# A change to a kernel

A Trainium2 kernel in raw Bass. Each change is traced through the code before it is run; then its result is given, and at the end why.

## The inputs

From the reference program:

~~~python
kernel_name = 'mk_recurrent_d1_jaxref_r4_e15d0d'
_drawn_inputs = setup_inputs
def setup_inputs(seed: int=0):
    np.random.seed(seed)
    _w = jnp.asarray
    def _L0_attn_setup():
        import jax, jax.numpy as jnp
        import numpy as np
        import math
        N_EMBD = 256
        N_HEAD = 16
        HEAD_DIM = N_EMBD // N_HEAD
        BLOCK_SIZE = 512
        ROPE_BASE = 10000.0
        B, T = (4, 512)
        def _rope_cache(n_pos):
            theta = 1.0 / ROPE_BASE ** (jnp.arange(0, HEAD_DIM, 2, dtype=jnp.float32) / HEAD_DIM)
            idx_theta = jnp.arange(n_pos, dtype=jnp.float32)[:, None] * theta[None, :]
            return (jnp.cos(idx_theta), jnp.sin(idx_theta))
        def _apply_rope(x):
            cos, sin = _rope_cache(x.shape[1])
            cos = cos[None, :, None, :]
            sin = sin[None, :, None, :]
            xs = x.reshape(*x.shape[:-1], HEAD_DIM // 2, 2)
            x0, x1 = (xs[..., 0], xs[..., 1])
            out = jnp.stack([x0 * cos - x1 * sin, x1 * cos + x0 * sin], axis=-1)
            return out.reshape(x.shape)
        key = jax.random.key(seed)
        ks = jax.random.split(key, 5)
        x = jax.random.normal(ks[0], (B, T, N_EMBD), dtype=jnp.float32)
        s1 = 1.0 / math.sqrt(N_EMBD)
        W_attn = jax.random.uniform(ks[1], (N_EMBD, 3 * N_EMBD), jnp.float32, -s1, s1)
        b_attn = jax.random.uniform(ks[2], (3 * N_EMBD,), jnp.float32, -s1, s1)
        W_proj = jax.random.uniform(ks[3], (N_EMBD, N_EMBD), jnp.float32, -s1, s1)
        b_proj = jax.random.uniform(ks[4], (N_EMBD,), jnp.float32, -s1, s1)
        return {'x': x, 'W_attn': W_attn, 'b_attn': b_attn, 'W_proj': W_proj, 'b_proj': b_proj}
    _L0_attn_in = _L0_attn_setup()
    def _L0_ffn_setup():
        import jax, jax.numpy as jnp
        import numpy as np
        DIM = 256
        HIDDEN = 768
        SCALE = 1.0 / 127.0
        def _dequant(w_int, dtype):
            return w_int.astype(dtype) * jnp.asarray(SCALE, dtype)
        key = jax.random.key(seed)
        k_x, k_g, k_u, k_d = jax.random.split(key, 4)
        x = jax.random.normal(k_x, (4, 512, DIM), dtype=jnp.float32)
        w_gate = jax.random.randint(k_g, (HIDDEN, DIM), -127, 128, dtype=jnp.int32)
        w_up = jax.random.randint(k_u, (HIDDEN, DIM), -127, 128, dtype=jnp.int32)
        w_down = jax.random.randint(k_d, (DIM, HIDDEN), -127, 128, dtype=jnp.int32)
        return {'x': x, 'w_gate': w_gate, 'w_up': w_up, 'w_down': w_down}
    _L0_ffn_in = _L0_ffn_setup()
    _d = {'L0_attn_x': _L0_attn_in['x'], 'L0_attn_W_attn': _L0_attn_in['W_attn'], 'L0_attn_b_attn': _L0_attn_in['b_attn'], 'L0_attn_W_proj': _L0_attn_in['W_proj'], 'L0_attn_b_proj': _L0_attn_in['b_proj'], 'L0_ffn_w_gate': _L0_ffn_in['w_gate'], 'L0_ffn_w_up': _L0_ffn_in['w_up'], 'L0_ffn_w_down': _L0_ffn_in['w_down']}
    _x0 = _d['L0_attn_x']
    _d['L0_attn_x'] = jax.random.normal(jax.random.fold_in(jax.random.key(seed), 1), (8, 1024, 256), dtype=_x0.dtype)
    del _x0
    return _d
def setup_inputs(seed=0):
    import zlib
    import numpy as np
    out = dict(_drawn_inputs(seed))
    spreads = {}
    factors = {}
    for name, (base, spread) in spreads.items():
        noise = np.random.default_rng([zlib.crc32(name.encode()), seed]).standard_normal(out[name].shape)
        drawn = base * np.exp(spread * noise) if base else spread * noise
        out[name] = jnp.asarray(drawn.astype(out[name].dtype))
    for name, factor in factors.items():
        out[name] = (out[name] * factor).astype(out[name].dtype)
    return out
~~~

## The kernel

This version passes the check below. Parts that the changes do not touch are left out, as marked.

~~~python
import numpy as np
import concourse.bass as bass
from concourse import mybir
from contextlib import ExitStack
B, T, C, H, D, HID = 8, 1024, 256, 16, 16, 768
P = 128
TT = T // P
GROUPS, GH = 4, 4
STEPS = 12
CH = 512
PARTS = 6
MROW = PARTS * D
LEAD = 16
NST, NMX, NP = 3, 2, 2 * GH
Q_PART = (0, 0, 1, 0, 1, 2)
K_PART = (0, 1, 0, 2, 1, 0)
XS = 2048.0
QSCALE = 1.0 / 127.0
EPS = 1e-5
NEG = -3.0e38
BLOCKS = [(0, k) for k in range(4)] + [(1, k) for k in range(8)]
def width(n):
    qc, kb = BLOCKS[n]
    return (qc + 1) * CH - max(qc * CH, kb * P)
def is_diag(n):
    qc, kb = BLOCKS[n]
    return kb >= 4 * qc
def pieces(s):
    if s < 4:
        return [(j, s, 0, P * (s + 1), True) for j in range(GH)]
    t, sub = 4 + (s - 4) // 2, (s - 4) % 2
    out = []
    for j in (2 * sub, 2 * sub + 1):
        out += [(j, t, 0, CH, False), (j, t, CH, P * (t - 3), True)]
    return out
TASKS = {
    (0, 1): [("QK", 1, 0, 0)],
    (0, 2): [("YT", 3, 1), ("QK", 1, 0, 1)],
    (0, 3): [("QK", 1, 1, 0), ("QK", 1, 1, 1)],
    (0, 4): [("FIN_T", 0), ("FIN_T", 1)],
    (0, 5): [("FIN_P", 0), ("FIN_T", 2)],
    (0, 6): [("YT", 0, 0), ("FIN_P", 1), ("FIN_O", 0)],
    (0, 7): [("FIN_T", 3), ("FIN_P", 2), ("FIN_O", 1)],
    (0, 8): [("MT", 1), ("FIN_P", 3), ("FIN_O", 2)],
    (0, 9): [("FIN_O", 3), ("UP", 0, 0)],
    (0, 10): [("V", 1, 0), ("UP", 0, 1)],
    (0, 11): [("V", 1, 1), ("UP", 0, 2)],
    (1, 0): [("UP", 0, 3)],
    (1, 1): [("UP", 0, 4)],
    (1, 2): [("YT", 0, 1), ("UP", 0, 5)],
    (1, 3): [("LNS", 0), ("DN", 0, 0), ("DN", 0, 1)],
    (1, 4): [("LNS", 1), ("UP", 1, 0)],
    (1, 5): [("LNS", 2), ("UP", 1, 1)],
    (1, 6): [("LNS", 3), ("YT", 1, 0), ("UP", 1, 2)],
    (1, 7): [("LNR",), ("UP", 1, 3)],
    (1, 8): [("LNA", 0), ("MT", 2), ("UP", 1, 4)],
    (1, 9): [("LNA", 1), ("UP", 1, 5)],
    (1, 10): [("LNA", 2)],
    (1, 11): [("LNA", 3), ("DN", 1, 0), ("DN", 1, 1)],
    (2, 0): [("TX", 0, 0), ("TX", 1, 0), ("TX", 0, 1), ("TX", 1, 1)],
    (2, 1): [("QK", 0, 0, 0), ("QK", 0, 0, 1)],
    (2, 2): [("YT", 1, 1), ("QK", 0, 1, 0)],
    (2, 3): [("QK", 0, 1, 1)],
    (2, 6): [("YT", 2, 0)],
    (2, 8): [("MT", 3)],
    (2, 9): [("V", 0, 0)],
    (2, 10): [("V", 0, 1)],
    (3, 2): [("YT", 2, 1)],
    (3, 6): [("YT", 3, 0)],
    (3, 8): [("MT", 0)],
}
PRO = ([("LNS", p) for p in range(4)] + [("LNR",)] + [("LNA", p) for p in range(4)]
       + [("TX", 0, 0), ("TX", 1, 0), ("TX", 0, 1), ("TX", 1, 1)]
       + [("QK", 0, 0, 0), ("QK", 0, 0, 1), ("QK", 0, 1, 0), ("QK", 0, 1, 1), ("V", 0, 0), ("V", 0, 1)]
       + [("MT", 0)])
EPI = ([("YT", 3, 1), ("FIN_T", 0), ("FIN_T", 1)]
       + [("FIN_P", 0), ("FIN_T", 2), ("FIN_P", 1), ("FIN_O", 0), ("FIN_T", 3), ("FIN_P", 2), ("FIN_O", 1)]
       + [("FIN_P", 3), ("FIN_O", 2), ("FIN_O", 3)])
def of_next(task):
    return task[0] in ("LNS", "LNR", "LNA", "TX") or task[:2] in (("QK", 0), ("V", 0)) or task == ("MT", 0)
def of_last(g, task):
    return task[0].startswith("FIN") or (g == 0 and task == ("YT", 3, 1))
def tasks_at(kind, g, n):
    return [t for t in TASKS.get((g, n), [])
            if not (kind == "first" and of_last(g, t)) and not (kind == "last" and of_next(t))]
ORDER = {"pro": PRO, "epi": EPI}
for _kind in ("first", "mid", "last"):
    ORDER[_kind] = [t for g in range(GROUPS) for n in range(STEPS) for t in tasks_at(_kind, g, n)]
class Tally:
    def __init__(self, events):
        self.seen = {k: [e for t in ORDER[k] for e in events(k, t)] for k in ORDER}
        n = {k: len(v) for k, v in self.seen.items()}
        self.base = {"pro": 0, "first": n["pro"], "mid": n["pro"] + n["first"]}
        self.each = n["mid"]
        self.base["last"] = self.base["mid"] + (B - 2) * self.each
        self.base["epi"] = self.base["last"] + n["last"]
    def at(self, kind, i, event):
        k = self.base[kind] + self.seen[kind].index(event) + 1
        return k + (i - 1) * self.each if kind == "mid" else k
def bank_uses():
    of = {}
    for kind in ("pro", "mid", "epi"):
        n = 0
        for t in ORDER[kind]:
            names = {"UP": ("gate", "up"), "LNS": (), "LNR": (), "LNA": (), "FIN_O": ()}.get(t[0], ("",))
            for name in names:
                of[kind, t, name] = n % 2
                n += 1
    for kind in ("first", "last"):
        of.update({(kind, t, name): b for (k, t, name), b in of.items() if k == "mid" and t in ORDER[kind]})
    return of
BANK = bank_uses()
FFN_SCALE = 0.5 * QSCALE ** 3 / XS ** 2
NEWTON = 3
LN_EACH = 2 * TT + 3 + 3 * NEWTON
USES = [Tally(lambda k, t, b=b: [(t, name) for name in ("", "gate", "up") if BANK.get((k, t, name)) == b])
        for b in range(2)]
BY = {name: Tally(lambda k, t, name=name: [t] if t[0] in name.split("+") else [])
      for name in ("TX", "QK", "UP+DN", "LNA", "YT", "FIN_P", "FIN_O", "MT")}
def tanh_before(kind, i, task):
    seen = BY["UP+DN"].seen[kind]
    k = seen.index(task) - 2
    if k >= 0:
        return kind, i, seen[k]
    return None if kind == "first" else ("mid", i - 1, seen[k])
def th_buffer(kind, task):
    return BY["UP+DN"].seen[kind].index(task) % 2
def ln_number(kind, i):
    return 0 if kind == "pro" else i + 1
def diag_count(i, g, n):
    return 2 * GH * (GROUPS * i + g) + (n if n < 4 else n - 4) + 1
def wait(eng, sem, count):
    if isinstance(count, int) and count <= 0:
        return
    eng.wait_ge(sem, count)
def stand(eng, sem):
    eng.sem_inc(sem, 1)
def build_program(nc, x, w_attn, b_attn, w_proj, b_proj, w_gate_t, w_up_t, w_down_t, rope_cos, rope_sin, out):
    fp32, bf16, fp16, i32 = mybir.dt.float32, mybir.dt.bfloat16, mybir.dt.float16, mybir.dt.int32
    ALU, ACT, AX = mybir.AluOpType, mybir.ActivationFunctionType, mybir.AxisListType
    parts_dram = nc.dram_tensor("parts_scratch", (2, 2, 3, P, T), bf16).ap()
    mrow_dram = nc.dram_tensor("maxima_scratch", (GROUPS, 3 * GH, T), bf16).ap()
    bias_dram = nc.dram_tensor("bias_scratch", (1, 2 * C), fp32).ap()
    x_tiles = x.rearrange("b (t p) c -> b p t c", p=P)
    out_tiles = out.rearrange("b (t p) c -> b p t c", p=P)
    with ExitStack() as ctx:
        def sb(name, shape, dt):
            return ctx.enter_context(nc.sbuf_tensor(name, shape, dt))
        def sem(name):
            return ctx.enter_context(nc.semaphore(name))
# ... lines 151 to 197 left out
        st = ctx.enter_context(nc.psum_tensor("st", [P, NST, CH], fp32))
        mx = ctx.enter_context(nc.psum_tensor("mx", [P, NMX, CH], fp32))
        acc = ctx.enter_context(nc.psum_tensor("acc", [P, CH], fp32))
        tb = ctx.enter_context(nc.psum_tensor("tb", [P, 2, CH], fp32))
# ... lines 202 to 238 left out
        def bank(kind, task, name=""):
            return BANK[kind, task, name]
        def use(kind, i, task, name=""):
            return USES[bank(kind, task, name)].at(kind, i, (task, name))
        def wait_ready(eng, kind, i, task, name=""):
            eng.wait_ge(task_ready[bank(kind, task, name)], use(kind, i, task, name))
        def wait_done(eng, kind, i, task, name=""):
            eng.wait_ge(task_free[bank(kind, task, name)], use(kind, i, task, name))
        def last_of_previous(kind, i):
            return kind, i, ("YT", 3, 1)
        def run(engine, body, prologue, epilogue):
            prologue()
            body("first", 0)
            with engine.Fori(1, B - 1) as i:
                body("mid", i)
            body("last", B - 1)
            epilogue()
        def max_steps(kind, i, g, n):
            ahead = STEPS * g + n + LEAD
            du, s = divmod(ahead, STEPS)
            if kind == "last" and du >= GROUPS:
                return None
            return 4 * i + du, du % GROUPS, s
# ... lines 262 to 268 left out
        def _(sp):
            def load_stack(i, g, unit):
                hf = g // 2
                sp.wait_ge(parts_out, 32 * (2 * i + hf + 1))
                stand(sp, sp_stand)
                wait(sp, st_ready, STEPS * GH * (unit - GROUPS + 1))
                for stack, part_of, which in ((q_st, Q_PART, 0), (k_st, K_PART, 1)):
                    for s in range(PARTS):
                        src = parts_dram[hf, which, part_of[s], 64 * (g % 2):64 * (g % 2) + 64, :]
                        sp.dma_start(stack[D * s:D * s + D, g, :, :],
                                     src.rearrange("(j d) n -> d j n", d=D)).then_inc(stack_in[g], 16)
            def store_parts(kind, i, hf):
                for which in range(2):
                    sp.wait_ge(qk_third, BY["QK"].at(kind, i, ("QK", hf, which, 1)))
                    sp.dma_start(parts_dram[hf, which].rearrange("a p n -> p a n"),
                                 parts[:, which, :, :]).then_inc(parts_out, 16)
            def load_x(i):
                stand(sp, sp_stand)
                sp.dma_start(xn, batch(x_tiles, i)).then_inc(x_in, 16)
            def batch(tiles, i):
                if isinstance(i, int):
                    return tiles[i]
                return tiles[bass.ds(i, 1)].rearrange("b p t c -> p (b t) c")
            def store_maxima(kind, i, g):
                wait_done(sp, kind, i, ("MT", g))
                sp.dma_start(mrow_dram[g], mT[:, :]).then_inc(mrow_out, 16)
                sp.wait_ge(mrow_out, 16 * BY["MT"].at(kind, i, ("MT", g)))
                sp.dma_start(q_st[MROW:MROW + 3, g, :, :],
                             mrow_dram[g].rearrange("(a j) n -> a j n", a=3)).then_inc(mrow_in[g], 16)
            def load_xo(kind, i, tp):
                buf = tp % 2
                wait(sp, o_out[buf], 16 * (2 * i + tp // 2))
                stand(sp, sp_stand)
                sp.dma_start(xo[:, buf, :, :], batch(x_tiles, i)[:, 2 * tp:2 * tp + 2, :]).then_inc(xo_in[buf], 16)
            def store_out(kind, i, tp, done_of):
                buf = tp % 2
                sp.wait_ge(o_ready, BY["FIN_O"].at(kind, i, ("FIN_O", tp)))
                stand(sp, sp_stand)
                sp.dma_start(batch(out_tiles, done_of)[:, 2 * tp:2 * tp + 2, :], xo[:, buf, :, :])\
                    .then_inc(o_out[buf], 16)
            def task(kind, i, g, t):
                if t == ("QK", 1, 1, 1):
                    store_parts(kind, i, 1)
                    load_stack(i, 2, 4 * i + 2)
                    load_stack(i, 3, 4 * i + 3)
                    if kind != "last":
                        load_x(i + 1)
                if t == ("QK", 0, 1, 1):
                    store_parts(kind, i, 0)
                    load_stack(i + 1, 0, 4 * i + 4)
                    load_stack(i + 1, 1, 4 * i + 5)
                if t[0] == "MT":
                    store_maxima(kind, i, t[1])
                if t[0] == "FIN_T" and t[1] < 2:
                    load_xo(kind, i - 1, t[1])
                if t[0] == "FIN_O":
                    store_out(kind, i, t[1], i - 1)
                    if t[1] < 2:
                        load_xo(kind, i - 1, t[1] + 2)
            def prologue():
                load_x(0)
                sp.dma_start(w_qkv[:, :, :], w_attn.rearrange("(k p) n -> p k n", p=P)).then_inc(w_in["attn"], 16)
                sp.dma_start(cosb, rope_cos.rearrange("p (a n) -> p a n", a=2)).then_inc(w_in["rope"], 16)
                sp.dma_start(sinb, rope_sin.rearrange("p (a n) -> p a n", a=2)).then_inc(w_in["rope"], 16)
                sp.dma_start(b_row[:, :], b_attn[:, 0:2 * C]).then_inc(w_in["bias"], 16)
                sp.wait_ge(w_ready, 2)
                sp.dma_start(bias_dram, b_row[:, :]).then_inc(b_back, 16)
# ... lines 336 to 338 left out
                sp.dma_start(b_v[:, :], b_attn[:, 2 * C:3 * C].broadcast_to([P, C])).then_inc(w_in["rest"], 16)
                sp.dma_start(b_pr[:, :], b_proj.broadcast_to([P, C])).then_inc(w_in["rest"], 16)
                sp.dma_start(w_pr[:, :, :], w_proj.rearrange("(k p) n -> p k n", p=P)).then_inc(w_in["proj"], 16)
                sp.dma_start(w_raw["gate"], w_gate_t.rearrange("(k p) n -> p k n", p=P)).then_inc(w_in["gate"], 16)
                sp.dma_start(w_raw["up"], w_up_t.rearrange("(k p) n -> p k n", p=P)).then_inc(w_in["up"], 16)
                sp.dma_start(w_raw["down"], w_down_t.rearrange("(k p) n -> p k n", p=P)).then_inc(w_in["down"], 16)
                store_parts("pro", 0, 0)
                load_stack(0, 0, 0)
                load_stack(0, 1, 1)
                store_maxima("pro", 0, 0)
            def body(kind, i):
                for g in range(GROUPS):
                    for n in range(STEPS):
                        for t in tasks_at(kind, g, n):
                            task(kind, i, g, t)
            def epilogue():
                for t in EPI:
                    task("epi", B, 0, t)
                for buf in range(2):
                    sp.wait_ge(o_out[buf], 16 * 2 * B)
            run(sp, body, prologue, epilogue)
        @block.tensor
        def _(pe):
            def take(kind, i, task, name=""):
                b = bank(kind, task, name)
                wait(pe, task_free[b], use(kind, i, task, name) - 1)
                return tb[:, b, :], task_ready[b]
            def scores(i, g, n, j):
                qc, kb = BLOCKS[n]
                w = width(n)
                index = STEPS * GH * (4 * i + g) + GH * n + j
                wait(pe, exp_done, index - NST + 1)
                if n == 0 and j == 0:
                    pe.wait_ge(mrow_in[g], 16 * (i + 1))
                q0 = (qc + 1) * CH - w
                nc.tensor.matmul(st[:, (GH * n + j) % NST, 0:w], k_st[0:MROW + 3, g, j, kb * P:(kb + 1) * P],
                                 q_st[0:MROW + 3, g, j, q0:q0 + w], start=True, stop=True).then_inc(st_ready, 1)
            def max_piece(unit, g, s, c, i_next):
                j, t, k0, w, _ = pieces(s)[c]
                if s == 0 and c == 0:
                    pe.wait_ge(stack_in[g], 16 * 2 * PARTS * (i_next + 1))
                index = (STEPS * unit + s) * GH + c
                wait(pe, mx_done, index - NMX + 1)
                nc.tensor.matmul(mx[:, c % NMX, 0:w], q_st[0:MROW, g, j, t * P:(t + 1) * P],
                                 k_st[0:MROW, g, j, k0:k0 + w], start=True, stop=True).then_inc(mx_ready, 1)
            def values(i, g, n):
                qc, kb = BLOCKS[n]
                w = width(n)
                if is_diag(n):
                    pe.wait_ge(tri_done, diag_count(i, g, n))
                else:
                    pe.wait_ge(exp_done, GH * (STEPS * (4 * i + g) + n + 1))
                if kb == 0:
                    wait(pe, acc_out, 2 * (4 * i + g) + qc)
                for j in range(GH):
                    mm = nc.tensor.matmul(acc[32 * j:32 * j + D + 1, CH - w:CH], v_pad[:, kb, GH * g + j, :],
                                          pexp[:, GH * (n % 2) + j, 0:w],
                                          start=kb == 0, stop=kb == 4 * qc + 3)
                mm.then_inc(pv_done, 1)
            def task(kind, i, g, t):
                if t[0] == "TX":
                    _, kt, c = t
                    pe.wait_ge(xn_ready, BY["LNA"].at(kind, i, ("LNA", 2 * c + 1)))
                    dst, ready = take(kind, i, t)
                    for tt in range(4):
# ... lines 404 to 406 left out
                if t[0] == "QK":
                    _, hf, which, c = t
                    if hf == 0 and which == 0 and c == 0:
                        pe.wait_ge(xT_ready, BY["TX"].at(kind, i, ("TX", 1, 1)))
                    dst, ready = take(kind, i, t)
                    col = which * C + hf * P
# ... lines 413 to 436 left out
                if t[0] == "DN":
                    _, c, tp = t
                    if tp == 0:
                        wait_done(pe, kind, i, ("UP", c, HID // P - 1), "up")
                    dst, ready = take(kind, i, t)
                    for t2 in range(2):
# ... lines 443 to 456 left out
                if t[0] == "FIN_T":
                    _, tp = t
                    if tp == 0:
                        wait_done(pe, kind, i, ("YT", 3, 1))
                    dst, ready = take(kind, i, t)
                    for kt in range(2):
# ... lines 463 to 466 left out
                if t[0] == "FIN_P":
                    _, tp = t
                    wait_done(pe, kind, i, ("FIN_T", tp))
                    dst, ready = take(kind, i, t)
                    for t2 in range(2):
# ... lines 472 to 475 left out
                    mm.then_inc(ready, 1)
                if t[0] == "MT":
                    pe.wait_ge(mp_chain, 5 * BY["MT"].at(kind, i, t))
                    dst, ready = take(kind, i, t)
                    for tt in range(TT):
# ... lines 481 to 483 left out
            def prologue():
                pe.wait_ge(const_ready, 3)
                for t in PRO[:-1]:
                    if t == ("QK", 0, 0, 0):
                        pe.wait_ge(w_ready, 1)
                    task("pro", 0, 0, t)
                for ahead in range(LEAD):
                    unit, s = divmod(ahead, STEPS)
                    for c in range(GH):
                        max_piece(unit, unit, s, c, 0)
                    if ahead == STEPS:
                        task("pro", 0, 0, ("MT", 0))
                pe.wait_ge(w_ready, 5)
                pe.wait_ge(w_in["proj"], 16)
                for tq in range(2):
                    wait_done(pe, "pro", 0, ("V", 0, tq))
            def body(kind, i):
                for g in range(GROUPS):
                    for n in range(STEPS):
                        ahead = max_steps(kind, i, g, n)
                        i_next = i + (STEPS * g + n + LEAD) // (STEPS * GROUPS)
                        if ahead:
                            unit, mg, s = ahead
                        for half in range(2):
                            for j in (2 * half, 2 * half + 1):
                                scores(i, g, n, j)
                            if half == 1:
                                if (g, n) != (0, 0):
                                    values(i, *divmod(STEPS * g + n - 1, STEPS))
                                elif kind != "first":
                                    values(i - 1, GROUPS - 1, STEPS - 1)
                            if ahead:
                                for c in (2 * half, 2 * half + 1):
                                    max_piece(unit, mg, s, c, i_next)
                        for t in tasks_at(kind, g, n):
                            task(kind, i, g, t)
            def epilogue():
                values(B - 1, GROUPS - 1, STEPS - 1)
                for t in EPI:
                    task("epi", B, 0, t)
            run(pe, body, prologue, epilogue)
        @block.scalar
        def _(act):
            def exps(i, g, n):
                w = width(n)
                for j in range(GH):
                    index = STEPS * GH * (4 * i + g) + GH * n + j
                    if j == 0:
                        wait(act, pv_done, STEPS * (4 * i + g) + n - 1)
                    act.wait_ge(st_ready, index + 1)
                    nc.scalar.activation(pexp[:, GH * (n % 2) + j, 0:w], st[:, (GH * n + j) % NST, 0:w], ACT.Exp,
                                         scale=1.0 / np.sqrt(D)).then_inc(exp_done, 1)
            def copy_acc(i, g, qc):
                act.wait_ge(pv_done, STEPS * (4 * i + g) + (4 if qc == 0 else STEPS))
                nc.scalar.activation(yT[:, qc, :], acc[:, :], ACT.Copy).then_inc(acc_out, 1)
            def task(kind, i, g, t):
                if t[0] == "TX":
                    _, kt, c = t
                    wait_ready(act, kind, i, t)
                    src = tb[:, bank(kind, t), :]
                    nc.scalar.activation(xnT[:, kt, c * CH:(c + 1) * CH], src, ACT.Copy)
                    nc.scalar.activation(xh[:, kt, c * CH:(c + 1) * CH], src, ACT.Copy, scale=XS)\
                        .then_inc(xT_ready, 1)
                if t[0] == "QK":
                    _, hf, which, c = t
                    k = BY["QK"].at(kind, i, t)
                    src = tb[:, bank(kind, t), :]
                    bias = b_qk[:, 2 * which + hf:2 * which + hf + 1]
                    wait_ready(act, kind, i, t)
                    wait(act, qk_rest, k - 2)
                    nc.scalar.activation(qkf[:, c, :], src, ACT.Identity, bias=bias)
                    if kind != "pro":
                        act.wait_ge(parts_out, 32 * (2 * i + 2 - hf))
                    nc.scalar.activation(parts[:, which, 0, c * CH:(c + 1) * CH], src, ACT.Identity, bias=bias)\
                        .then_inc(task_free[bank(kind, t)], 1)
                if t[0] == "UP":
                    _, c, m = t
                    wait_ready(act, kind, i, t, "gate")
                    wait_th(kind, i, t)
                    nc.scalar.activation(th[:, th_buffer(kind, t), :], tb[:, bank(kind, t, "gate"), :],
                                         ACT.Tanh, scale=0.5 * QSCALE / XS).then_inc(th_ready, 1)
                if t[0] == "DN":
                    wait_ready(act, kind, i, t)
                    wait_th(kind, i, t)
                    nc.scalar.activation(th[:, th_buffer(kind, t), :], tb[:, bank(kind, t), :],
                                         ACT.Tanh, scale=0.5 * FFN_SCALE).then_inc(th_ready, 1)
                if t[0] == "FIN_T":
                    _, tp = t
                    wait_ready(act, kind, i, t)
                    b = bank(kind, t)
                    nc.scalar.activation(ynT[:, tp % 2, :, :], tb[:, b, :].rearrange("p (k n) -> p k n", k=2),
                                         ACT.Copy).then_inc(task_free[b], 1)
                if t[0] == "MT":
                    k = BY["MT"].at(kind, i, t)
                    b = bank(kind, t)
                    wait_ready(act, kind, i, t)
                    wait(act, mrow_out, 16 * (k - 1))
                    nc.scalar.activation(mT[:, :], tb[0:3 * GH, b, :].bitcast(bf16), ACT.Copy)\
                        .then_inc(task_free[b], 1)
            def wait_th(kind, i, t):
                before = tanh_before(kind, i, t)
                if before:
                    wait_done(act, *before, "gate" if before[2][0] == "UP" else "")
            def prologue():
                act.wait_ge(b_back, 32)
                for t in PRO:
                    task("pro", 0, 0, t)
            def body(kind, i):
                for g in range(GROUPS):
                    for n in range(STEPS):
                        if n == 0 and (g > 0 or kind != "first"):
                            exps(i, g, n)
                            copy_acc(i if g else i - 1, (g - 1) % GROUPS, 1)
                        else:
                            exps(i, g, n)
                        if n == 4:
                            copy_acc(i, g, 0)
                        for t in tasks_at(kind, g, n):
                            task(kind, i, g, t)
            def epilogue():
                copy_acc(B - 1, GROUPS - 1, 1)
                for t in EPI:
                    task("epi", B, 0, t)
            run(act, body, prologue, epilogue)
        @block.vector
        def _(dve):
            def max_take(unit, g, s):
                par = g % 2
                for c, (j, t, k0, w, diag) in enumerate(pieces(s)):
                    index = (STEPS * unit + s) * GH + c
                    dve.wait_ge(mx_ready, index + 1)
                    dst = mx_b[:, par, j, t - 4:t - 3] if k0 else mx_a[:, par, j, t:t + 1]
                    src = mx[:, c % NMX, 0:w]
                    if diag:
                        wait(dve, mx_done, index - 1)
                        stand(dve, dve_stand)
                        nc.vector.tensor_tensor_reduce(out=junk[:, c % 2, 0:w], in0=src, in1=tri[:, CH - w:CH],
                                                       scale=1.0, scalar=NEG, op0=ALU.add, op1=ALU.max,
                                                       accum_out=dst).then_inc(mx_done, 1)
                    else:
                        nc.vector.reduce_max(dst, src, AX.X).then_inc(mx_done, 1)
            def mp_step(ins, count):
                ins.then_inc(mp_chain, 1)
                dve.wait_ge(mp_chain, count)
            def split_maxima(kind, i, t, unit):
                par = t[1] % 2
                base = 5 * (BY["MT"].at(kind, i, t) - 1)
                m = mx_a[:, par, :, :]
                m_t = mx_a[:, par, :, :].rearrange("p j t -> p t j")
                r_t = mx_r[:, :, :].rearrange("p j t -> p t j")
                dve.wait_ge(mx_done, STEPS * GH * (unit + 1))
                mp_step(nc.vector.tensor_tensor(m[:, :, 4:8], m[:, :, 4:8], mx_b[:, par, :, :], ALU.max), base + 1)
                wait(dve, mrow_out, 16 * (BY["MT"].at(kind, i, t) - 1))
                mp_step(nc.vector.tensor_scalar(mx_p[:, :, 0, :], m_t, -1.0, None, ALU.mult), base + 2)
                mp_step(nc.vector.scalar_tensor_tensor(out=r_t, in0=m_t, scalar=-1.0, in1=mx_p[:, :, 0, :],
                                                       op0=ALU.mult, op1=ALU.subtract), base + 3)
                mp_step(nc.vector.tensor_copy(mx_p[:, :, 1, :], r_t), base + 4)
                nc.vector.tensor_tensor(mx_p[:, :, 2, :], r_t, mx_p[:, :, 1, :], ALU.subtract).then_inc(mp_chain, 1)
            def ln_step(ins, kind, i, k):
                ins.then_inc(ln_chain, 1)
                dve.wait_ge(ln_chain, LN_EACH * ln_number(kind, i) + k)
            def task(kind, i, g, t):
                if t[0] == "LNS":
                    _, p = t
                    if p == 0:
                        dve.wait_ge(x_in, 16 * (ln_number(kind, i) + 1))
                    for e in range(2):
# ... lines 651 to 653 left out
                        ln_step(nc.vector.bn_aggr(lnv[:, tt, :], ln6[:, tt, :]), kind, i, 2 * tt + 2)
                if t[0] == "LNR":
                    k = 2 * TT
                    ln_step(nc.vector.tensor_scalar(lne[:, :], lnv[:, :, 1], EPS, None, ALU.add), kind, i, k + 1)
# ... lines 658 to 677 left out
                if t[0] == "TX":
                    _, kt, c = t
                    b = bank(kind, t)
                    dve.wait_ge(xT_ready, BY["TX"].at(kind, i, t))
                    nc.vector.scalar_tensor_tensor(out=xl[:, kt, c * CH:(c + 1) * CH], in0=tb[:, b, :], scalar=XS,
                                                   in1=xh[:, kt, c * CH:(c + 1) * CH], op0=ALU.mult,
# ... lines 684 to 715 left out
                if t[0] == "DN":
# ... lines 717 to 720 left out
                    if kind != "first" and (c, tp) == (0, 0):
                        dve.wait_ge(so_scaled, BY["FIN_P"].at(kind, i, ("FIN_P", 3)))
                    nc.vector.scalar_tensor_tensor(
                        out=g2[:, 4 * c + 2 * tp:4 * c + 2 * tp + 2, :].rearrange("p t c -> p (t c)"),
# ... lines 725 to 751 left out
                if t[0] == "FIN_O":
                    _, tp = t
                    k = BY["FIN_O"].at(kind, i, t)
                    dve.wait_ge(so_scaled, k)
                    dve.wait_ge(xo_in[tp % 2], 16 * (2 * (i - 1) + tp // 2 + 1))
# ... lines 757 to 759 left out
            def turn(we, wo, cos, sin, tmp, count):
                for dst, a, b in ((tmp[0], we, cos), (tmp[1], wo, sin), (tmp[2], wo, cos), (tmp[3], we, sin)):
                    last = nc.vector.tensor_tensor(dst, a, b, ALU.mult)
                last.then_inc(w_chain, 1)
                dve.wait_ge(w_chain, count)
                nc.vector.tensor_tensor(we, tmp[0], tmp[1], ALU.subtract)
                return nc.vector.tensor_tensor(wo, tmp[2], tmp[3], ALU.add)
            def prologue():
                nc.vector.memset(acc[:, :], 0.0)
# ... lines 769 to 781 left out
                for t in PRO[9:-1]:
                    if t[0] == "V" and t[2] == 0:
                        dve.wait_ge(w_in["rest"], 32)
                        dve.wait_ge(ones_ready, 2)
# ... lines 786 to 791 left out
                nc.vector.tensor_copy(w_dn[:, :, :], w_raw["down"]).then_inc(w_ready, 1)
                dve.wait_ge(const_ready, 4)
                for ahead in range(LEAD):
                    unit, s = divmod(ahead, STEPS)
                    if ahead == STEPS:
                        split_maxima("pro", 0, ("MT", 0), 0)
                    max_take(unit, unit, s)
                dve.wait_ge(w_ready, 5)
            def body(kind, i):
                for g in range(GROUPS):
                    for n in range(STEPS):
                        ahead = max_steps(kind, i, g, n)
                        for t in tasks_at(kind, g, n):
                            if t[0] == "MT":
                                split_maxima(kind, i, t, 4 * i + g + 1)
                        if ahead:
                            max_take(*ahead)
                        for t in tasks_at(kind, g, n):
                            task(kind, i, g, t)
            def epilogue():
                for t in EPI:
                    task("epi", B, 0, t)
            run(dve, body, prologue, epilogue)
        @block.gpsimd
        def _(pool):
            def mask(i, g, n):
                pool.wait_ge(exp_done, GH * (STEPS * (4 * i + g) + n + 1))
                stand(pool, pool_stand)
                t = pexp[:, GH * (n % 2):GH * (n % 2) + GH, 0:P]
                nc.gpsimd.affine_select(out=t, in_=t, compare_op=ALU.is_ge, fill=0.0, base=0,
                                        pattern=[[0, GH], [1, P]], channel_multiplier=-1).then_inc(tri_done, 1)
            def task(kind, i, g, t):
                if t[0] == "QK":
                    _, hf, which, c = t
                    pool.wait_ge(qk_second, BY["QK"].at(kind, i, t))
                    part = parts[:, which, :, c * CH:(c + 1) * CH]
                    nc.gpsimd.tensor_tensor(part[:, 2, :], qkr[:, c, :], part[:, 1, :], ALU.subtract)\
                        .then_inc(qk_third, 1)
                if t[0] == "FIN_P":
                    _, tp = t
                    wait_done(pool, kind, i, t)
                    s = so[:, tp % 2, :]
                    nc.gpsimd.tensor_tensor(s, s, g2[:, 2 * tp:2 * tp + 2, :].rearrange("p t c -> p (t c)"),
                                            ALU.mult).then_inc(so_scaled, 1)
            def prologue():
                pool.memset(ident[:, :], 0.0).then_inc(const0, 1)
                pool.memset(ident16[:, :], 0.0).then_inc(const0, 1)
                pool.memset(tri[:, :], 0.0).then_inc(const0, 1)
                pool.wait_ge(const0, 3)
                for m in (ident, ident16):
                    pool.affine_select(out=m[:, :], in_=m[:, :], compare_op=ALU.not_equal, fill=1.0, base=0,
                                       pattern=[[-1, P]], channel_multiplier=1).then_inc(const_ready, 1)
                pool.wait_ge(const_ready, 2)
                pool.memset(k_st[MROW:MROW + 3, :, :, :].rearrange("p g j n -> p (g j n)").bitcast(fp32),
                            float(np.uint32(0x3F803F80).view(np.float32))).then_inc(const_ready, 1)
                pool.wait_ge(const_ready, 3)
                pool.affine_select(out=tri[:, CH - P:CH], in_=tri[:, CH - P:CH], compare_op=ALU.is_ge, fill=NEG,
                                   base=0, pattern=[[-1, P]], channel_multiplier=1).then_inc(const_ready, 1)
                pool.memset(v_pad[:, :, 0:8, D:D + 1], 1.0).then_inc(ones_ready, 1)
                pool.memset(v_pad[:, :, 8:16, D:D + 1], 1.0).then_inc(ones_ready, 1)
                for t in PRO:
                    task("pro", 0, 0, t)
            def body(kind, i):
                for g in range(GROUPS):
                    for n in range(STEPS):
                        if is_diag(n):
                            mask(i, g, n)
                        for t in tasks_at(kind, g, n):
                            task(kind, i, g, t)
            def epilogue():
                for t in EPI:
                    task("epi", B, 0, t)
            run(pool, body, prologue, epilogue)
_OUT = ((B, T, C), "float32")
def kernel(**inputs):
    import concourse.bacc as _bacc
    from concourse import mybir as _mybir
    from concourse.bass_utils import run_bass_kernel_spmd as _run
    theta = 1.0 / np.power(np.float32(10000.0), np.arange(0, D, 2, dtype=np.float32) / np.float32(D))
    angle = (np.arange(H, dtype=np.float32)[:, None] * theta.astype(np.float32)[None, :]).astype(np.float32)
    tables = {n: np.ascontiguousarray(np.broadcast_to(np.tile(f(angle).astype(np.float32).reshape(1, -1), (1, 2)),
# ... lines 873 to 887 left out
    for name, a in arrays.items():
        a = np.ascontiguousarray(a)
        maps[f"in_{name}"] = a
        args.append(nc.dram_tensor(f"in_{name}", a.shape, _mybir.dt.from_np(a.dtype), kind="ExternalInput").ap())
    shape, dtype = _OUT
    out = nc.dram_tensor("out_0", shape, _mybir.dt.from_np(np.dtype(dtype)), kind="ExternalOutput").ap()
    build_program(nc, *args, out)
    r = _run(nc, [maps], core_ids=[0])
    return r.results[0]["out_0"]
~~~

## The check

Each version is built for the chip and then run in the instruction-level simulator with its race detector on. The run must end, and the outputs must be finite and agree with the reference within bounds. A version can fail by a data race, a semaphore race, a deadlock, NaN or inf, wrong values, a read of memory that it has not written, or a refusal by the build. The simulator fills memory that was never written with NaN and refuses most reads of bytes that still belong to an earlier tile.

## Change 1, to the kernel above

~~~diff
--- before.py
+++ after.py
@@ -83,6 +83,9 @@
 def tasks_at(kind, g, n):
     return [t for t in TASKS.get((g, n), [])
             if not (kind == "first" and of_last(g, t)) and not (kind == "last" and of_next(t))]
+def tasks_before(kind, g, n):
+    return tasks_at(kind, *divmod(STEPS * g + n - 1, STEPS)) if (g, n) != (0, 0) else []
+assert not TASKS.get((GROUPS - 1, STEPS - 1))
 ORDER = {"pro": PRO, "epi": EPI}
 for _kind in ("first", "mid", "last"):
     ORDER[_kind] = [t for g in range(GROUPS) for n in range(STEPS) for t in tasks_at(_kind, g, n)]
@@ -319,8 +322,9 @@
                     load_stack(i + 1, 1, 4 * i + 5)
                 if t[0] == "MT":
                     store_maxima(kind, i, t[1])
-                if t[0] == "FIN_T" and t[1] < 2:
-                    load_xo(kind, i - 1, t[1])
+                if t == ("YT", 2, 1):
+                    load_xo(kind, i, 0)
+                    load_xo(kind, i, 1)
                 if t[0] == "FIN_O":
                     store_out(kind, i, t[1], i - 1)
                     if t[1] < 2:
@@ -524,9 +528,9 @@
             run(pe, body, prologue, epilogue)
         @block.scalar
         def _(act):
-            def exps(i, g, n):
+            def exps(i, g, n, heads):
                 w = width(n)
-                for j in range(GH):
+                for j in heads:
                     index = STEPS * GH * (4 * i + g) + GH * n + j
                     if j == 0:
                         wait(act, pv_done, STEPS * (4 * i + g) + n - 1)
@@ -591,15 +595,14 @@
             def body(kind, i):
                 for g in range(GROUPS):
                     for n in range(STEPS):
+                        exps(i, g, n, (0, 1))
+                        for t in tasks_before(kind, g, n):
+                            task(kind, i, g, t)
+                        exps(i, g, n, (2, 3))
                         if n == 0 and (g > 0 or kind != "first"):
-                            exps(i, g, n)
                             copy_acc(i if g else i - 1, (g - 1) % GROUPS, 1)
-                        else:
-                            exps(i, g, n)
                         if n == 4:
                             copy_acc(i, g, 0)
-                        for t in tasks_at(kind, g, n):
-                            task(kind, i, g, t)
             def epilogue():
                 copy_acc(B - 1, GROUPS - 1, 1)
                 for t in EPI:
@@ -607,9 +610,10 @@
             run(act, body, prologue, epilogue)
         @block.vector
         def _(dve):
-            def max_take(unit, g, s):
+            def max_take(unit, g, s, which=range(GH)):
                 par = g % 2
-                for c, (j, t, k0, w, diag) in enumerate(pieces(s)):
+                for c in which:
+                    j, t, k0, w, diag = pieces(s)[c]
                     index = (STEPS * unit + s) * GH + c
                     dve.wait_ge(mx_ready, index + 1)
                     dst = mx_b[:, par, j, t - 4:t - 3] if k0 else mx_a[:, par, j, t:t + 1]
@@ -805,9 +809,11 @@
                             if t[0] == "MT":
                                 split_maxima(kind, i, t, 4 * i + g + 1)
                         if ahead:
-                            max_take(*ahead)
-                        for t in tasks_at(kind, g, n):
+                            max_take(*ahead, (0, 1))
+                        for t in tasks_before(kind, g, n):
                             task(kind, i, g, t)
+                        if ahead:
+                            max_take(*ahead, (2, 3))
             def epilogue():
                 for t in EPI:
                     task("epi", B, 0, t)
@@ -854,10 +860,10 @@
             def body(kind, i):
                 for g in range(GROUPS):
                     for n in range(STEPS):
+                        for t in tasks_before(kind, g, n):
+                            task(kind, i, g, t)
                         if is_diag(n):
                             mask(i, g, n)
-                        for t in tasks_at(kind, g, n):
-                            task(kind, i, g, t)
             def epilogue():
                 for t in EPI:
                     task("epi", B, 0, t)
~~~

### Trace

1. The diff, hunk by hunk.
   - Module level: adds `tasks_before`, which returns the tasks of the step before (empty at (0,0)), and an assert that step (3,11) has no tasks.
   - SP `task`: `load_xo` for tp 0 and 1 moves from `FIN_T` (argument i-1) to `("YT", 2, 1)` (argument i). Touches `xo`, `xo_in`, `o_out`.
   - ACT `exps`: takes a tuple of heads. Touches `pexp`, `st`, `st_ready`, `exp_done`.
   - ACT `body`: heads 0,1, then the tasks of the step before, then heads 2,3, then `copy_acc`.
   - DVE `max_take`: takes a subset of pieces. Touches `mx`, `mx_done`, `mx_ready`.
   - DVE `body`: pieces 0,1, then the tasks of the step before, then pieces 2,3.
   - Pool `body`: the tasks of the step before come ahead of `mask`.
   - PE `body` is not in the diff. It still runs `tasks_at(kind, g, n)` at the end of step n.

2. Names and coverage. (3,11) is absent from `TASKS`, so the assert holds. `tasks_before` at (g,0) reads (g-1,11) through `divmod(12*g-1, 12)`, so no task is dropped: (0,11) runs at (1,0), (1,11) at (2,0). Order within each kind stays that of `ORDER`, so the `Tally` counts still match. This closes.

3. Moved loads on SP. Does `xo` get overwritten too early? At body i, (3,2), `load_xo(kind, i, 0)` waits `o_out[0] >= 16*(2*i + 0)`. The stores of tp 0 and 2 for batches 0..i-1 number 2*i, all issued by (0,9) of body i. The old call in body i+1 passed the same argument i. At i = 0 the count is 0 and the wait is skipped. In `epi` no `("YT", 2, 1)` exists, and the last body loads batch 7 with i = 7. The reader waits `xo_in[tp % 2] >= 16*(2*(i-1) + tp//2 + 1)`, and per buffer the order stays tp, tp+2. The wait on `o_out` closes this one.

4. Split exponentials. Does leaving the `pv_done` wait to j == 0 expose heads 2,3? Heads 0..3 still issue in order on one queue, and the wait `pv_done >= STEPS*(4i+g)+n-1` stands ahead of all of them. PE's `scores` for index m waits `exp_done >= m-2`; head 3 of step n therefore needs head 0 of step n, which precedes the tasks on ACT. PE can issue all four scores of a step once ACT has reached its first pair. This closes.

5. Split maxima. Piece 2 on PE waits `mx_done >= index-1`, meaning piece 0 done; piece 3 needs piece 1. DVE handles 0 and 1 ahead of the tasks. So within step n, once PE has entered it, PE can get through all scores and pieces. `junk[:, c % 2]` is still guarded by `wait(dve, mx_done, index - 1)`. This closes.

6. The skew between PE and the consumers. PE issues a task of step n at the end of step n. ACT reaches its share of that task after `exps(i, g, n+1, (0, 1))`, which waits `st_ready >= index+1` for scores of step n+1. DVE reaches its share after `max_take(*ahead, (0, 1))` of step n+1, which waits `mx_ready >= index+1` for pieces of step n+1. PE issues both only after all tasks of step n. Question: does any PE task of step n need the release of another task of the same step n?

7. The release rule. `take` runs `wait(pe, task_free[b], use(kind, i, task, name) - 1)`: the previous use of the same bank must be freed. `tb` has two banks and `bank_uses` alternates `n % 2`. A step with at most two uses waits only on earlier steps, whose tasks ACT and DVE reach in step n. A step with three or more uses waits on itself.

8. First body, early steps. The mid numbering gives QK(1,0,0) bank 0, YT(3,1) 1, QK(1,0,1) 0, QK(1,1,0) 1, QK(1,1,1) 0, and `first` keeps these without YT(3,1). At (0,2) PE waits for QK(1,0,0), freed after ACT's first pair of step 2, which PE has issued already. At (0,3) QK(1,1,1) waits for QK(1,0,1) of step 2: same reasoning. Steps (0,6), (0,8) and (0,9) in `first` have one, one and two uses. All pass.

9. Step (0,10) in `first`: V(1,0), then UP(0,1) with gate and up. Continuing the mid count: FIN_T0 1, FIN_T1 0, FIN_P0 1, FIN_T2 0, YT(0,0) 1, FIN_P1 0, FIN_T3 1, FIN_P2 0, MT1 1, FIN_P3 0, UP(0,0) gate 1, up 0, V(1,0) 1, UP(0,1) gate 0, up 1. The prologue has five bank-1 uses; in `first` bank 1 then carries QK(1,1,0) as 6, YT(0,0) 7, MT1 8, gate 9, V(1,0) 10, up of UP(0,1) 11. That up must wait `task_free[1] >= 10`, the release of V(1,0) from the same step. PE's lines for V and UP are left out, so this case rests on the uniform `take` and is checked against a printed one next.

10. Step (2,0): four TX, kept in `first` because only `last` drops `of_next`. The printed PE code calls `dst, ready = take(kind, i, t)` for each TX. Four consecutive uses alternate banks p, 1-p, p, 1-p, so the third, TX(0,1), needs TX(0,0) freed. ACT's TX branch is fully printed: it reads `tb` and increments only `xT_ready`. DVE's TX waits `xT_ready` for that very task. The increment of `task_free` is in the left-out tail of DVE's TX; Pool and SP have no TX branch. Whatever the tail holds, it follows the `xT_ready` wait.

11. The cycle in numbers at i = 0. PE sits at the end of (2,0) on TX(0,1). ACT must run TX(0,0) in step (2,1), after head 0 of that step: `st_ready >= 12*4*2 + 4*1 + 0 + 1 = 101`. PE has issued scores up to index 99, giving `st_ready` 100. DVE is at ahead = 25+16 = 41, unit 3, s 5, piece 0: `mx_ready >= (36+5)*4 + 1 = 165`, while PE has issued 164. PE waits for TX(0,0), and both consumers wait for PE. No other engine increments these semaphores, so the cycle does not depend on timing. In the old code ACT and DVE ran the tasks of step n inside step n, so the release came.

12. Pool and `copy_acc`. Pool's tasks before `mask(n)` wait on DVE work of step n that follows pieces PE has issued; no cycle there. `copy_acc` at n == 4 waits for four values blocks, and block 3 is issued by PE in step 4; it closes.

13. Weighing. The moved loads and the split loops keep their waits. The fixed fault is the one-step delay of the consumers while PE's tasks stay in place: a step with more than two `tb` uses blocks PE on a release that ACT and DVE reach only after PE's next step. It should be met in the first body, at (0,10) by the uniform bank rule and at (2,0) by printed lines at the latest. The forecast is a hang.

Verdict before the run: it deadlocks (chance of passing: 3 in 100).

### Result

The version deadlocked.

~~~text
DeadlockException: Deadlock detected!
simulate(): machine quiescent with 45 timeline(s) still parked — deadlock:
  core 0 I-11988: parked on SemWait { wait: SyncWait { sync_type: semaphore, id: 139, ant_name: Some("exp_done"), wait_mode: sem_ge_imm, wait_value: Some(48), wait_reg: None }, receive_overhead_ns: 8 }
  core 0 I-143: parked on SemWait { wait: SyncWait { sync_type: semaphore, id: 120, ant_name: Some("task_free1"), wait_mode: sem_ge_imm, wait_value: Some(22), wait_reg: None }, receive_overhead_ns: 0 }
  core 0 I-6023: parked on SemWait { wait: SyncWait { sync_type: semaphore, id: 138, ant_name: Some("st_ready"), wait_mode: sem_ge_imm, wait_value: Some(45), wait_reg: None }, receive_overhead_ns: 8 }
[cut]
~~~

## Trying a fix

Steps 7 and 9 found it. ACT's `st_ready` 45 is head 0 of (0,11), but PE has issued 44 scores and stands in (0,10); `exp_done` 48 is Pool's mask and `task_free1` 22 is SP at MT 2. PE's own line is cut; `tasks_before` must move its tasks too.

~~~diff
--- before.py
+++ after.py
@@ -520,6 +520,7 @@
                                 for c in (2 * half, 2 * half + 1):
                                     max_piece(unit, mg, s, c, i_next)
-                        for t in tasks_at(kind, g, n):
-                            task(kind, i, g, t)
+                            if half == 0:
+                                for t in tasks_before(kind, g, n):
+                                    task(kind, i, g, t)
             def epilogue():
                 values(B - 1, GROUPS - 1, STEPS - 1)
~~~

PE now issues scores 0,1 and pieces 0,1 before the previous step's tasks, which is all that ACT and DVE await before theirs, so a third use of `tb` gets its release. Task order and every count stay. Later tasks still precede the values and scores that need them: MT of step 8 runs in step 9. The risk is an ordering in left-out lines, or a fault of the earlier `xo` loads in the first body. A pass is likely. Chance of passing: 86 in 100.

The patched version passed the check.

The pass confirms that PE's unmoved tasks were the fault; the patched version was not run on a chip. The patch cures it and adds no wait. It gives up PE's lead of a step: PE now issues a task between the pairs of the step in which its consumers run it. By the printed waits, `half == 1` would serve too (not run). The moved `load_xo` was not tested alone.

## Why change 1 failed

The rule is the code's `wait(pe, task_free[b], use(kind, i, task, name) - 1)`: a third `tb` use in one group of tasks needs the release of the first. Before the change ACT and DVE ran step n's tasks behind work of step n alone, which PE had already issued. A chip would hang too (not run): the waits are unsatisfiable, which the Trainium skill's page on debugging hangs lists as a cause.

The trace in hindsight. The forecast was right. Steps 6, 7 and 9 decided it. Recounted, bank 1 has five prologue uses, V(1,0) is use 10 and the up of UP(0,1) is use 11. Step 11's 101 against 100 and 165 against 164 also hold.

Step 9 rested on left-out V and UP lines. The message places PE in (0,10), as step 9 did, but the wait on which PE stands is in its cut part. The stop at (2,0) was never reached by the failing version. The patched version passes (2,0) with its four TX still in one group, so the group's size alone was not the fault. It also keeps the moved `load_xo`, to which the check made no objection, as step 3 argued.

To carry over. When consumers of a two-bank rotation are moved one step behind their producer, count the bank uses the producer issues per step: a third one waits for a release that the consumers reach only after the producer's next step.
